# A change to a kernel

A Trainium2 kernel in Tile. Each change is traced through the code before it is run; then its result is given, and at the end why.

## The inputs

The reference program's inputs, by name, type and shape:

~~~text
x: float32 [16, 192, 56, 56]
L0_conv_Wk: float32 [192, 192]
L0_conv_Wv: float32 [192, 192]
L0_conv_Wr: float32 [192, 192]
L0_conv_Wo: float32 [192, 192]
L0_conv_ln_g: float32 [192]
L0_conv_ln_b: float32 [192]
L0_conv_w_decay: float32 [192]
L0_conv_u: float32 [192]
L1_conv_Wk: float32 [192, 192]
L1_conv_Wv: float32 [192, 192]
L1_conv_Wr: float32 [192, 192]
L1_conv_Wo: float32 [192, 192]
L1_conv_ln_g: float32 [192]
L1_conv_ln_b: float32 [192]
L1_conv_w_decay: float32 [192]
L1_conv_u: float32 [192]
L2_conv_Wk: float32 [192, 192]
L2_conv_Wv: float32 [192, 192]
L2_conv_Wr: float32 [192, 192]
L2_conv_Wo: float32 [192, 192]
L2_conv_ln_g: float32 [192]
L2_conv_ln_b: float32 [192]
L2_conv_w_decay: float32 [192]
L2_conv_u: float32 [192]
L3_conv_conv_w: float32 [192, 384]
L3_conv_conv_b: float32 [192]
L3_conv_bn_gamma: float32 [192]
L3_conv_bn_beta: float32 [192]
L3_conv_bn_mean: float32 [192]
L3_conv_bn_var: float32 [192]
~~~

## The kernel

This version passes the check below.

~~~python
from contextlib import ExitStack
import numpy as np
import concourse.bass as bass
import concourse.tile as tile
from concourse import mybir
from concourse._compat import with_exitstack
F32 = mybir.dt.float32
AF = mybir.ActivationFunctionType
ALU = mybir.AluOpType
P = 128
C = 192
H = 56
W = 56
T = H * W
CH = 224
NCH = T // CH
WCOLS = 448
SHIFT = 2 * W
NEG_INF = -1e38
EPS = 1e-5
NLAYERS = 3
TABLES = "natural_log_exp_and_others"
NPAR = 4
GAMMA_, BETA_, DECAY_, U_ = range(4)
CONVB, BNG, BNB, BNM, BNV = range(NPAR * NLAYERS, NPAR * NLAYERS + 5)
NVEC = NPAR * NLAYERS + 5
@with_exitstack
def kernel_body(ctx: ExitStack, tc: tile.TileContext, x, wproj, wconv, wconst, ones, vecs, out):
    nc = tc.nc
    V, S, G, PE = nc.vector, nc.scalar, nc.gpsimd, nc.tensor
    npairs = x.shape[0] // 2
    const = ctx.enter_context(tc.tile_pool(name="const", bufs=1))
    big = ctx.enter_context(tc.tile_pool(name="big", bufs=3))
    work = ctx.enter_context(tc.tile_pool(name="work", bufs=20))
    half = ctx.enter_context(tc.tile_pool(name="half", bufs=4))
    small = ctx.enter_context(tc.tile_pool(name="small", bufs=2))
    psum = ctx.enter_context(tc.tile_pool(name="psum", bufs=3, space=bass.MemoryType.PSUM))
    psvar = ctx.enter_context(tc.tile_pool(name="psvar", bufs=1, space=bass.MemoryType.PSUM))
    AC = slice(0, 3, 2)
    ngen = [0]
    def name(s):
        ngen[0] += 1
        return f"{s}_{ngen[0]}"
    def wtile(s, n=CH):
        return work.tile([P, 3, n], F32, tag="w", name=name(s))
    def pstile(s):
        return psum.tile([P, 3, 256], F32, tag="ps", name=name(s))
    def dram_parts(ap, pr, lo, n):
        b0, b1 = 2 * pr, 2 * pr + 1
        cols = slice(lo, lo + n)
        return [
            (slice(0, P), 0, ap[b0, 0:P, cols]),
            (slice(0, 64), 1, ap[b0, P:C, cols]),
            (slice(64, P), 1, ap[b1, P:C, cols]),
            (slice(0, P), 2, ap[b1, 0:P, cols]),
        ]
    def load_x(pr):
        xt = big.tile([P, 3, T], F32, tag="big", name=name("x"))
        n = T // 2
        for lo in range(0, T, n):
            for rows, j, d in dram_parts(x, pr, lo, n):
                nc.sync.dma_start(xt[rows, j, lo : lo + n], d)
        return xt
    x_cur = load_x(0)
    vec = const.tile([P, NVEC, 2], F32, tag="vec", name="vec")
    nc.scalar.dma_start(vec, vecs)
    gmat = const.tile([P, WCOLS], F32, tag="gmat", name="gmat")
    cmat = const.tile([P, WCOLS], F32, tag="cmat", name="cmat")
    nc.scalar.dma_start(gmat, wconst[0])
    nc.scalar.dma_start(cmat, wconst[1])
    one = const.tile([P, P], F32, tag="one", name="one")
    nc.scalar.dma_start(one, ones)
    wsb = []
    for l in range(NLAYERS):
        ws = []
        for i in range(4):
            w = const.tile([P, WCOLS], F32, tag=f"w{l}_{i}", name=f"w{l}_{i}")
            nc.scalar.dma_start(w, wproj[l, i])
            ws.append(w)
        wsb.append(ws)
    wcx = const.tile([P, WCOLS], F32, tag="wcx", name="wcx")
    wcj = const.tile([P, WCOLS], F32, tag="wcj", name="wcj")
    nc.scalar.dma_start(wcx, wconv[0])
    nc.scalar.dma_start(wcj, wconv[1])
    eps = const.tile([P, 1], F32, tag="eps", name="eps")
    G.memset(eps, EPS)
    def project(ps, terms, n):
        last = len(terms) - 1
        for j in (0, 2):
            rows = slice(0, 64) if j == 0 else slice(64, P)
            for i, (w, r) in enumerate(terms):
                PE.matmul(ps[:, j, :n], w[:, 0:P], r(slice(0, P), j), start=(i == 0), stop=False)
                PE.matmul(ps[:, j, :n], w[rows, C : C + P], r(rows, 1), start=False, stop=(i == last))
            if j == 0:
                for i, (w, r) in enumerate(terms):
                    PE.matmul(ps[:, 1, :n], w[:, C + P : WCOLS], r(slice(0, P), 1), start=(i == 0), stop=False)
                    PE.matmul(ps[0:64, 1, :n], w[:, P:C], r(slice(0, P), 0), start=False, stop=(i == last))
                    PE.matmul(ps[64:P, 1, :n], w[:, P:C], r(slice(0, P), 2), start=False, stop=(i == last))
    def of(t):
        return lambda rows, j: t[rows, j, :]
    def by_channel(fn):
        fn(AC, 0)
        fn(slice(1, 2), 1)
    def layer_params(l):
        b = NPAR * l
        w = const.tile([P, 2], F32, tag=f"dec{l}", name=f"dec{l}")
        nw = const.tile([P, 2], F32, tag=f"ndec{l}", name=f"ndec{l}")
        S.activation(nw, vec[:, b + DECAY_, :], AF.Exp)
        V.tensor_scalar(w, nw, -1.0, None, ALU.mult)
        wo = wsb[l][3]
        bt = small.tile([P, 3, 1], F32, tag="s3", name=name("lnb"))
        V.tensor_copy(bt[:, 0, :], vec[:, b + BETA_, 0:1])
        V.tensor_copy(bt[:, 1, :], vec[:, b + BETA_, 1:2])
        V.tensor_copy(bt[:, 2, :], vec[:, b + BETA_, 0:1])
        ps = pstile("pswob")
        project(ps, [(wo, of(bt))], 1)
        wob = const.tile([P, 2], F32, tag=f"wob{l}", name=f"wob{l}")
        V.tensor_copy(wob[:, 0:1], ps[:, 0, 0:1])
        V.tensor_copy(wob[:, 1:2], ps[:, 1, 0:1])
        V.tensor_scalar(wo[:, 0:C], wo[:, 0:C], vec[:, b + GAMMA_, 0:1], None, ALU.mult)
        V.tensor_scalar(wo[:, C:WCOLS], wo[:, C:WCOLS], vec[:, b + GAMMA_, 1:2], None, ALU.mult)
        return w, nw, vec[:, b + U_, :], wob
    def conv_params():
        inv = const.tile([P, 2], F32, tag="inv", name="inv")
        cb = const.tile([P, 2], F32, tag="cb", name="cb")
        tmp = const.tile([P, 2], F32, tag="cbt", name="cbt")
        S.activation(inv, vec[:, BNV, :], AF.Sqrt, bias=eps)
        V.reciprocal(inv, inv)
        V.tensor_mul(inv, inv, vec[:, BNG, :])
        V.tensor_sub(tmp, vec[:, CONVB, :], vec[:, BNM, :])
        V.tensor_mul(tmp, tmp, inv)
        V.tensor_add(cb, tmp, vec[:, BNB, :])
        return inv, cb
    params = [layer_params(l) for l in range(NLAYERS)]
    conv_inv, conv_bias = conv_params()
    def new_stats():
        return small.tile([P, 3, NCH, 6], F32, tag="stats", name=name("stats"))
    def chunk_stats(stats, xt, c):
        for j in range(3):
            V.bn_stats(stats[:, j, c, :], xt[:, j, c * CH : (c + 1) * CH])
    def group_norm(stats):
        mv = small.tile([P, 3, 2], F32, tag="mv", name=name("mv"))
        for j in range(3):
            V.bn_aggr(mv[:, j, :], stats[:, j, :, :].rearrange("p c s -> p (c s)"))
        ps = pstile("psgm")
        project(ps, [(gmat, lambda rows, j: mv[rows, j, 0:1])], 1)
        nm = small.tile([P, 3, 1], F32, tag="nm", name=name("nm"))
        V.tensor_scalar(nm, ps[:, :, 0:1], -1.0, None, ALU.mult)
        t = small.tile([P, 3, 1], F32, tag="gt", name=name("gt"))
        V.tensor_add(t, mv[:, :, 0:1], nm)
        V.tensor_mul(t, t, t)
        V.tensor_add(t, t, mv[:, :, 1:2])
        ps = pstile("psgv")
        project(ps, [(gmat, of(t))], 1)
        rstd = small.tile([P, 3, 1], F32, tag="rstd", name=name("rstd"))
        tc.keep_in_program_order(S.activation(rstd, ps[:, :, 0:1], AF.Sqrt, bias=eps))
        V.reciprocal(rstd, rstd)
        return nm, rstd
    def normalize(dst, xt, c, nm, rstd):
        for j in range(3):
            G.tensor_scalar(dst[:, j, :], xt[:, j, c * CH : (c + 1) * CH], nm[:, j, :], rstd[:, j, :], ALU.add, ALU.mult)
    class Chunk:
        pass
    def pipeline(chunks, stages):
        todo = []
        for c in chunks:
            s = Chunk()
            s.c, s.cols, s.prev = c, slice(c * CH, (c + 1) * CH), todo[-1] if todo else None
            todo.append(s)
        for step in range(len(todo) + max(lag for _, lag in stages)):
            for stage, lag in stages:
                if 0 <= step - lag < len(todo):
                    stage(todo[step - lag])
    def wkv_stages(prm, k, wv, fwd):
        w, nw, u, _ = prm
        if fwd:
            first, last, before, after = 0, CH, slice(0, CH), slice(1, CH + 1)
            order = slice(None, None, 1)
        else:
            first, last, before, after = CH, 0, slice(1, CH + 1), slice(0, CH)
            order = slice(None, None, -1)
        def scan(s, key, init, data0, data1, op0, op1):
            t = wtile(key, CH + 1)
            if s.prev is None:
                G.memset(t[:, :, first : first + 1], init)
                start = t[:, :, first : first + 1]
            else:
                start = getattr(s.prev, key)[:, :, last : last + 1]
                G.tensor_copy(t[:, :, first : first + 1], start)
            for j in range(3):
                V.tensor_tensor_scan(
                    t[:, j, after][:, order], data0(j), data1[:, j, :][:, order], start[:, j, :], op0, op1
                )
            setattr(s, key, t)
        def weights(s):
            kc = k[:, :, s.cols]
            scan(s, "o", NEG_INF, lambda j: w[:, j % 2 : j % 2 + 1].to_broadcast([P, CH]), kc, ALU.add, ALU.max)
            d = wtile("d")
            V.tensor_sub(d, kc, s.o[:, :, before])
            s.a2, s.b2, s.a, s.bw = wtile("a2"), wtile("b2"), wtile("a"), wtile("bw")
            def clamps(js, i):
                col = slice(i, i + 1)
                S.activation(s.a2[:, js, :], d[:, js, :], AF.Relu, bias=nw[:, col], scale=1.0)
                S.activation(s.b2[:, js, :], d[:, js, :], AF.Relu, bias=w[:, col], scale=-1.0)
                V.tensor_scalar(s.a[:, js, :], d[:, js, :], u[:, col], 0.0, ALU.add, ALU.max)
                V.tensor_scalar(s.bw[:, js, :], d[:, js, :], u[:, col], 0.0, ALU.add, ALU.min)
            by_channel(clamps)
            S.activation(s.a2, s.a2, AF.Exp, scale=-1.0)
            S.activation(s.b2, s.b2, AF.Exp, scale=-1.0)
            S.activation(s.a, s.a, AF.Exp, scale=-1.0)
            S.activation(s.bw, s.bw, AF.Exp)
        def sums(s):
            v_ps = pstile("vps")
            project(v_ps, [(wv, of(s.xn))], CH)
            v = v_ps[:, :, :CH]
            a2 = lambda j: s.a2[:, j, :][:, order]
            scan(s, "q", 0.0, a2, s.b2, ALU.mult, ALU.add)
            s.den = wtile("den")
            G.tensor_mul(s.den, s.a, s.q[:, :, before])
            G.tensor_add(s.den, s.den, s.bw)
            bv = wtile("bv")
            V.tensor_mul(bv, s.b2, v)
            s.num = wtile("num")
            V.tensor_mul(s.num, s.bw, v)
            scan(s, "p", 0.0, a2, bv, ALU.mult, ALU.add)
            V.tensor_mul(s.a, s.a, s.p[:, :, before])
            V.tensor_add(s.num, s.num, s.a)
        def inverse(s):
            s.inv = wtile("inv")
            S.activation(s.inv, s.den, AF.Ln)
            S.activation(s.inv, s.inv, AF.Exp, scale=-1.0)
            G.tensor_mul(s.den, s.den, s.inv)
        def minus_y(s, dst):
            V.tensor_mul(s.num, s.num, s.inv)
            V.scalar_tensor_tensor(dst, s.den, 2.0, s.num, ALU.subtract, ALU.mult)
        return weights, sums, inverse, minus_y
    def wkv_layer(l, xt, stats):
        _, _, _, wob = prm = params[l]
        wk, wv, wr, wo = wsb[l]
        nm, rstd = group_norm(stats)
        tc.keep_in_program_order(S.preload_act_table_set(TABLES))
        k = big.tile([P, 3, T], F32, tag="big", name=name("k"))
        yf = big.tile([P, 3, T], F32, tag="big", name=name("yf"))
        new = new_stats()
        def keys(s):
            s.xn = wtile("xn")
            normalize(s.xn, xt, s.c, nm, rstd)
            kps = pstile("kps")
            project(kps, [(wk, of(s.xn))], CH)
            S.activation(k[:, :, s.cols], kps[:, :, :CH], AF.Copy)
        weights, sums, inverse, minus_y = wkv_stages(prm, k, wv, True)
        def forward_out(s):
            minus_y(s, yf[:, :, s.cols])
        pipeline(
            range(NCH),
            [(keys, 0), (sums, 1), (inverse, 1), (forward_out, 1), (weights, 0)],
        )
        def gate(s):
            s.xn = wtile("xn")
            normalize(s.xn, xt, s.c, nm, rstd)
            rps = pstile("rps")
            project(rps, [(wr, of(s.xn))], CH)
            s.sg = wtile("sg")
            e = wtile("e")
            r = rps[:, :, :CH]
            S.activation(s.sg, r, AF.Relu, scale=-1.0)
            S.activation(e, r, AF.Abs)
            S.activation(e, e, AF.Exp, scale=-1.0)
            S.activation(e, e, AF.Ln, bias=1.0)
            G.tensor_add(s.sg, s.sg, e)
            S.activation(s.sg, s.sg, AF.Exp, scale=-1.0)
        weights, sums, inverse, minus_y = wkv_stages(prm, k, wv, False)
        def mix(s):
            h = s.inv
            minus_y(s, h)
            V.tensor_add(h, h, yf[:, :, s.cols])
            V.scalar_tensor_tensor(h, h, -0.5, s.sg, ALU.mult, ALU.mult)
            cps = pstile("cps")
            project(cps, [(cmat, of(h))], CH)
            s.hc = wtile("hc")
            S.activation(s.hc, cps[:, :, :CH], AF.Copy)
        def variance(s):
            sq = wtile("sq")
            G.tensor_mul(sq, s.hc, s.hc)
            vp = psvar.tile([P, 2, 512], F32, tag="var", name=name("var"))
            for i, rows in ((0, slice(0, 64)), (1, slice(64, P))):
                PE.matmul(vp[:, i, :CH], one, sq[:, 2 * i, :], start=True, stop=False)
                PE.matmul(vp[:, i, :CH], one[rows, :], sq[rows, 1, :], start=False, stop=True)
            ve = half.tile([P, 2, CH], F32, tag="h", name=name("ve"))
            s.rs = rs = half.tile([P, 2, CH], F32, tag="h", name=name("rs"))
            t = half.tile([P, 2, CH], F32, tag="h", name=name("nt"))
            S.activation(ve, vp[:, :, :CH], AF.Identity, bias=eps)
            S.activation(rs, ve, AF.Ln)
            S.activation(rs, rs, AF.Exp, scale=-0.5)
            G.tensor_mul(t, rs, rs)
            G.tensor_mul(t, t, ve)
            G.tensor_scalar(t, t, -0.5, 1.5, ALU.mult, ALU.add)
            G.tensor_mul(rs, rs, t)
        def project_out(s):
            ops = pstile("ops")
            project(ops, [(wo, of(s.hc))], CH)
            y, rs = wtile("y"), s.rs
            V.tensor_mul(y[:, AC, :], ops[:, AC, :CH], rs)
            V.tensor_mul(y[0:64, 1, :], ops[0:64, 1, :CH], rs[0:64, 0, :])
            V.tensor_mul(y[64:P, 1, :], ops[64:P, 1, :CH], rs[64:P, 1, :])
            def residual(js, i):
                V.scalar_tensor_tensor(
                    xt[:, js, s.cols], y[:, js, :], wob[:, i : i + 1], xt[:, js, s.cols], ALU.add, ALU.add
                )
            by_channel(residual)
            chunk_stats(new, xt, s.c)
        pipeline(
            reversed(range(NCH)),
            [(inverse, 1), (gate, 0), (variance, 2), (weights, 0), (sums, 0), (project_out, 2), (mix, 1)],
        )
        return new
    def graph_conv(pr, xt, xn, nm, rstd):
        for c in range(NCH):
            normalize(xn[:, :, c * CH : (c + 1) * CH], xt, c, nm, rstd)
        for c in range(NCH):
            lo = c * CH
            cols = slice(lo, lo + CH)
            m, ml = wtile("m"), wtile("ml")
            cuts = [(0, CH)] if 0 < c < NCH - 1 else [(0, SHIFT), (SHIFT, CH - SHIFT)]
            for off, n in cuts:
                up, dn = (lo + off - SHIFT) % T, (lo + off + SHIFT) % T
                V.tensor_max(m[:, :, off : off + n], xn[:, :, up : up + n], xn[:, :, dn : dn + n])
            xr = xn[:, :, cols].rearrange("p j (r w) -> p j r w", w=W)
            mr = ml.rearrange("p j (r w) -> p j r w", w=W)
            V.tensor_max(mr[:, :, :, 2 : W - 2], xr[:, :, :, 0 : W - 4], xr[:, :, :, 4:W])
            V.tensor_max(mr[:, :, :, 0:2], xr[:, :, :, W - 2 : W], xr[:, :, :, 2:4])
            V.tensor_max(mr[:, :, :, W - 2 : W], xr[:, :, :, W - 4 : W - 2], xr[:, :, :, 0:2])
            V.tensor_max(m, m, ml)
            V.tensor_max(m, m, xn[:, :, cols])
            G.tensor_sub(m, m, xn[:, :, cols])
            ps = pstile("cv")
            project(ps, [(wcx, lambda rows, j: xn[rows, j, cols]), (wcj, of(m))], CH)
            g = wtile("g")
            def gelu(js, i):
                S.activation(
                    g[:, js, :], ps[:, js, :CH], AF.Gelu,
                    bias=conv_bias[:, i : i + 1], scale=conv_inv[:, i : i + 1],
                )
            by_channel(gelu)
            V.tensor_add(xt[:, :, cols], xt[:, :, cols], g)
            if c % 2 == 1:
                for rows, j, dst in dram_parts(out, pr, lo - CH, 2 * CH):
                    nc.sync.dma_start(dst, xt[rows, j, lo - CH : lo + CH])
    for pr in range(npairs):
        xt = x_cur
        stats = new_stats()
        for c in range(NCH):
            chunk_stats(stats, xt, c)
        for l in range(NLAYERS):
            stats = wkv_layer(l, xt, stats)
        nm, rstd = group_norm(stats)
        xn = big.tile([P, 3, T], F32, tag="big", name=name("xn"))
        if pr + 1 < npairs:
            x_cur = load_x(pr + 1)
        graph_conv(pr, xt, xn, nm, rstd)
def _pack(w):
    z = np.zeros((P, WCOLS), w.dtype)
    z[:, 0:C] = w[0:P, :]
    z[0:64, C : C + P] = w[P:C, 0:P]
    z[64:P, C : C + P] = w[P:C, 0:P]
    z[0:64, C + P : C + P + 64] = w[P:C, P:C]
    z[64:P, C + P + 64 : WCOLS] = w[P:C, P:C]
    return z
def _column(v):
    return np.stack([v[0:P], np.concatenate([v[P:C], v[P:C]])], axis=1)
def _lay_out(inputs):
    x = np.asarray(inputs["x"])
    x = x.reshape(x.shape[0], C, T)
    layer = [{k: np.asarray(inputs[f"L{l}_conv_{k}"]) for k in ("Wk", "Wv", "Wr", "Wo", "ln_g", "ln_b", "w_decay", "u")} for l in range(NLAYERS)]
    conv = {k: np.asarray(inputs[f"L3_conv_{k}"]) for k in ("conv_w", "conv_b", "bn_gamma", "bn_beta", "bn_mean", "bn_var")}
    wproj = np.stack([np.stack([_pack(q[k].T) for k in ("Wk", "Wv", "Wr", "Wo")]) for q in layer])
    wconv = np.stack([_pack(conv["conv_w"][:, 0:C].T), _pack(conv["conv_w"][:, C : 2 * C].T)])
    cols = []
    for q in layer:
        cols += [_column(q[k]) for k in ("ln_g", "ln_b", "w_decay", "u")]
    cols += [_column(conv[k]) for k in ("conv_b", "bn_gamma", "bn_beta", "bn_mean", "bn_var")]
    vecs = np.stack(cols, axis=1)
    group = np.kron(np.eye(32), np.full((6, 6), 1.0 / 6)).astype(np.float32)
    centre = (np.eye(C) - 1.0 / C).astype(np.float32)
    wconst = np.stack([_pack(group), _pack(centre)])
    ones = np.full((P, P), 1.0 / C, np.float32)
    return {"x": x, "wproj": wproj, "wconv": wconv, "wconst": wconst, "ones": ones, "vecs": vecs}
def kernel(**inputs):
    import concourse.bacc as _bacc
    from concourse.bass_utils import run_bass_kernel_spmd as _run
    shape = tuple(np.asarray(inputs["x"]).shape)
    nc = _bacc.Bacc("TRN2", target_bir_lowering=False, num_devices=1)
    arrays, args = {}, []
    for key, a in _lay_out(inputs).items():
        a = np.ascontiguousarray(a)
        arrays[f"in_{key}_dram"] = a
        args.append(nc.dram_tensor(f"in_{key}_dram", a.shape, mybir.dt.from_np(a.dtype), kind="ExternalInput").ap())
    args.append(nc.dram_tensor("out_0_dram", (shape[0], C, T), F32, kind="ExternalOutput").ap())
    with tile.TileContext(nc) as tc:
        kernel_body(tc, *args)
    r = _run(nc, [arrays], core_ids=[0])
    return r.results[0]["out_0_dram"].reshape(shape)
~~~

## The check

Each version is built for the chip and then run in the instruction-level simulator with its race detector on. The run must end, and the outputs must be finite and agree with the reference within bounds. A version can fail by a data race, a semaphore race, a deadlock, NaN or inf, wrong values, a read of memory that it has not written, or a refusal by the build. The simulator fills memory that was never written with NaN and refuses most reads of bytes that still belong to an earlier tile. Tile gives a tile its slot at its first write; tiles of one tag take their slots in the order in which the code first writes them, while other ready work may be reordered; a deadlock over slots is found when the kernel is built.

## Change 1, to the kernel above

~~~diff
--- before.py
+++ after.py
@@ -5,6 +5,7 @@
 from concourse import mybir
 from concourse._compat import with_exitstack
 F32 = mybir.dt.float32
+I32 = mybir.dt.int32
 AF = mybir.ActivationFunctionType
 ALU = mybir.AluOpType
 P = 128
@@ -20,12 +21,20 @@
 EPS = 1e-5
 NLAYERS = 3
 TABLES = "natural_log_exp_and_others"
+L = 448
+NL = T // L
+FCOLS = 640
+GCOLS = 576
+SUM_MAX = 1e15
+EDGE_MIN = 1e-16
+UW_MIN, UW_MAX = -4.0, 16.0
+MEAN_MAX = 16.0
 NPAR = 4
 GAMMA_, BETA_, DECAY_, U_ = range(4)
 CONVB, BNG, BNB, BNM, BNV = range(NPAR * NLAYERS, NPAR * NLAYERS + 5)
 NVEC = NPAR * NLAYERS + 5
 @with_exitstack
-def kernel_body(ctx: ExitStack, tc: tile.TileContext, x, wproj, wconv, wconst, ones, vecs, out):
+def general_path(ctx: ExitStack, tc: tile.TileContext, x, wproj, wconv, wconst, ones, vecs, out):
     nc = tc.nc
     V, S, G, PE = nc.vector, nc.scalar, nc.gpsimd, nc.tensor
     npairs = x.shape[0] // 2
@@ -358,6 +367,429 @@
         if pr + 1 < npairs:
             x_cur = load_x(pr + 1)
         graph_conv(pr, xt, xn, nm, rstd)
+@with_exitstack
+def fast_path(ctx: ExitStack, tc: tile.TileContext, flag, x, wproj, wfold, wcfold, wconst, wgroup, sums, picks, vecs, out):
+    nc = tc.nc
+    V, S, G, PE = nc.vector, nc.scalar, nc.gpsimd, nc.tensor
+    npairs = x.shape[0] // 2
+    const = ctx.enter_context(tc.tile_pool(name="fconst", bufs=1))
+    wpool = ctx.enter_context(tc.tile_pool(name="fweights", bufs=1))
+    keep = ctx.enter_context(tc.tile_pool(name="fkeep", bufs=1))
+    work = ctx.enter_context(tc.tile_pool(name="fwork", bufs=6))
+    row = ctx.enter_context(tc.tile_pool(name="frow", bufs=2))
+    small = ctx.enter_context(tc.tile_pool(name="fsmall", bufs=2))
+    psum = ctx.enter_context(tc.tile_pool(name="fpsum", bufs=7, space=bass.MemoryType.PSUM))
+    psconst = ctx.enter_context(tc.tile_pool(name="fpsconst", bufs=1, space=bass.MemoryType.PSUM))
+    AC = slice(0, 3, 2)
+    LO, HI = slice(0, 64), slice(64, P)
+    ngen = [0]
+    def name(s):
+        ngen[0] += 1
+        return f"{s}_{ngen[0]}"
+    def wtile(s):
+        return work.tile([P, 3, L], F32, tag="w", name=name(s))
+    def bank(s):
+        return psum.tile([P, 512], F32, tag="ps", name=name(s))
+    def stile(s, n=1):
+        return small.tile([P, 3, n], F32, tag=s, name=name(s))
+    def by_channel(fn):
+        fn(AC, 0)
+        fn(slice(1, 2), 1)
+    def column(j):
+        return slice(j % 2, j % 2 + 1)
+    def load_x(pr):
+        tiles = []
+        b0, b1 = 2 * pr, 2 * pr + 1
+        for c in range(NL):
+            t = keep.tile([P, 3, L + 1], F32, tag=f"s{pr % 2}c{c}", name=name("x"))
+            cols = slice(c * L, (c + 1) * L)
+            nc.sync.dma_start(t[:, 0, 0:L], x[b0, 0:P, cols])
+            nc.sync.dma_start(t[LO, 1, 0:L], x[b0, P:C, cols])
+            nc.sync.dma_start(t[HI, 1, 0:L], x[b1, P:C, cols])
+            nc.sync.dma_start(t[:, 2, 0:L], x[b1, 0:P, cols])
+            tiles.append(t)
+        return tiles
+    x_next = load_x(0)
+    vec = const.tile([P, NVEC, 2], F32, tag="vec", name="fvec")
+    nc.scalar.dma_start(vec, vecs)
+    gmat = const.tile([P, GCOLS], F32, tag="gmat", name="fgmat")
+    nc.scalar.dma_start(gmat, wgroup)
+    ones = const.tile([P, 3, 32], F32, tag="sums", name="fsums")
+    nc.scalar.dma_start(ones, sums)
+    pick = const.tile([P, 3, P], F32, tag="picks", name="fpicks")
+    nc.scalar.dma_start(pick, picks)
+    wos = []
+    for l in range(NLAYERS):
+        w = const.tile([P, WCOLS], F32, tag=f"wo{l}", name=f"fwo{l}")
+        nc.scalar.dma_start(w, wproj[l, 3])
+        wos.append(w)
+    eps = const.tile([P, 1], F32, tag="eps", name="feps")
+    G.memset(eps, EPS)
+    eps4 = const.tile([P, 1], F32, tag="eps4", name="feps4")
+    G.memset(eps4, 4 * EPS)
+    def load_weights(l):
+        kv = wpool.tile([P, 2, FCOLS], F32, tag="kv", name=name("wkv"))
+        nc.scalar.dma_start(kv, wfold[l, :, 0:2, :])
+        r = wpool.tile([P, 1, FCOLS], F32, tag="r", name=name("wr"))
+        nc.scalar.dma_start(r, wfold[l, :, 2:3, :])
+        return kv, r
+    def packed(w):
+        return lambda j, k: {
+            (0, 0): w[:, 0:P], (2, 0): w[:, 0:P],
+            (0, 1): w[LO, C : C + P], (2, 1): w[HI, C : C + P],
+            (1, 1): w[:, C + P : WCOLS], (1, 0): w[:, P:C], (1, 2): w[:, P:C],
+        }[j, k]
+    def folded(w):
+        return lambda j, k: {
+            (0, 0): w[:, 0:P], (2, 0): w[:, C : C + P],
+            (0, 1): w[LO, 2 * C : 2 * C + P], (2, 1): w[HI, 2 * C : 2 * C + P],
+            (1, 1): w[:, 2 * C + P : FCOLS], (1, 0): w[:, P:C], (1, 2): w[:, C + P : 2 * C],
+        }[j, k]
+    def full_rows(w):
+        return lambda j, k: {
+            (0, 0): w[:, 0:P], (2, 0): w[:, 0:P],
+            (0, 1): w[:, C : C + P], (2, 1): w[:, C + P : C + 2 * P],
+            (1, 1): w[:, C + 2 * P : GCOLS], (1, 0): w[:, P:C], (1, 2): w[:, P:C],
+        }[j, k]
+    def project(ps, terms, n):
+        last = len(terms) - 1
+        for i, (w, r) in enumerate(terms):
+            PE.matmul(ps[0][:, :n], w(0, 0), r(slice(0, P), 0), start=(i == 0), stop=False)
+            PE.matmul(ps[2][:, :n], w(2, 0), r(slice(0, P), 2), start=(i == 0), stop=False)
+            PE.matmul(ps[0][:, :n], w(0, 1), r(LO, 1), start=False, stop=(i == last))
+            PE.matmul(ps[2][:, :n], w(2, 1), r(HI, 1), start=False, stop=(i == last))
+        project_rest(ps[1], terms, n)
+    def project_rest(ps, terms, n):
+        last = len(terms) - 1
+        for i, (w, r) in enumerate(terms):
+            PE.matmul(ps[:, :n], w(1, 1), r(slice(0, P), 1), start=(i == 0), stop=False)
+            PE.matmul(ps[LO, :n], w(1, 0), r(slice(0, P), 0), start=False, stop=(i == last))
+            PE.matmul(ps[HI, :n], w(1, 2), r(slice(0, P), 2), start=False, stop=(i == last))
+    def project_small(ps, w, r, n):
+        for j in (0, 2):
+            PE.matmul(ps[:, j * n : j * n + n], w(j, 0), r(slice(0, P), j), start=True, stop=False)
+            PE.matmul(ps[:, j * n : j * n + n], w(j, 1), r(slice(0, P), 1), start=False, stop=True)
+        project_rest(ps[:, n : 2 * n], [(w, r)], n)
+    def banks(s):
+        return [bank(s) for _ in range(3)]
+    def of(t):
+        return lambda rows, j: t[rows, j, :]
+    NOK = 2 * 3 * NL + 3
+    ok = const.tile([P, NOK], F32, tag="ok", name="fok")
+    G.memset(ok, 1.0)
+    def require(cols, value, limit, op):
+        t = small.tile([P, cols.stop - cols.start], F32, tag=f"t{cols.stop - cols.start}", name=name("req"))
+        V.tensor_scalar(t, value, limit, None, op)
+        V.tensor_tensor(ok[:, cols], ok[:, cols], t, ALU.min)
+    decays = psconst.tile([P, 2 * NLAYERS], F32, tag="decays", name="fdecays")
+    def layer_params(l):
+        b = NPAR * l
+        dec = decays[:, 2 * l : 2 * l + 2]
+        cc = const.tile([P, 2], F32, tag=f"cc{l}", name=f"fcc{l}")
+        edge = const.tile([P, 2], F32, tag=f"edge{l}", name=f"fedge{l}")
+        w = small.tile([P, 2], F32, tag="p2", name=name("w"))
+        S.activation(w, vec[:, b + DECAY_, :], AF.Exp)
+        S.activation(dec, w, AF.Exp, scale=-1.0)
+        S.activation(edge, w, AF.Exp, scale=-float(T))
+        uw = small.tile([P, 2], F32, tag="p2", name=name("uw"))
+        V.tensor_sub(uw, vec[:, b + U_, :], w)
+        require(slice(0, 2), uw, UW_MIN, ALU.is_ge)
+        require(slice(0, 2), uw, UW_MAX, ALU.is_le)
+        S.activation(cc, uw, AF.Exp)
+        V.tensor_scalar(cc, cc, -1.0, None, ALU.add)
+        wo = wos[l]
+        bt = stile("lnb")
+        for j in range(3):
+            V.tensor_copy(bt[:, j, :], vec[:, b + BETA_, column(j)])
+        ps = banks("pswob")
+        project(ps, [(packed(wo), of(bt))], 1)
+        wob = const.tile([P, 2], F32, tag=f"wob{l}", name=f"fwob{l}")
+        V.tensor_copy(wob[:, 0:1], ps[0][:, 0:1])
+        V.tensor_copy(wob[:, 1:2], ps[1][:, 0:1])
+        V.tensor_scalar(wo[:, 0:C], wo[:, 0:C], vec[:, b + GAMMA_, 0:1], None, ALU.mult)
+        V.tensor_scalar(wo[:, C:WCOLS], wo[:, C:WCOLS], vec[:, b + GAMMA_, 1:2], None, ALU.mult)
+        rest = small.tile([P, C], F32, tag="rest", name=name("rest"))
+        V.tensor_copy(rest[:, 0:P], wo[:, C : C + P])
+        V.tensor_copy(rest[LO, P:C], wo[LO, C + P : C + P + 64])
+        V.tensor_copy(rest[HI, P:C], wo[HI, C + P + 64 : WCOLS])
+        ps = banks("psctr")
+        project(ps, [(packed(cmat), lambda rows, j: rest[rows, :] if j == 1 else wo[rows, 0:C])], C)
+        V.tensor_copy(wo[:, 0:C], ps[0][:, 0:C])
+        V.tensor_copy(wo[:, C : C + P], ps[1][:, 0:P])
+        V.tensor_copy(wo[LO, C + P : C + P + 64], ps[1][LO, P:C])
+        V.tensor_copy(wo[HI, C + P + 64 : WCOLS], ps[1][HI, P:C])
+        return dec, cc, edge, wob, packed(wo)
+    def conv_params():
+        inv = const.tile([P, 2], F32, tag="inv", name="finv")
+        cb = const.tile([P, 2], F32, tag="cb", name="fcb")
+        tmp = const.tile([P, 2], F32, tag="cbt", name="fcbt")
+        S.activation(inv, vec[:, BNV, :], AF.Sqrt, bias=eps)
+        V.reciprocal(inv, inv)
+        V.tensor_mul(inv, inv, vec[:, BNG, :])
+        V.tensor_sub(tmp, vec[:, CONVB, :], vec[:, BNM, :])
+        V.tensor_mul(tmp, tmp, inv)
+        V.tensor_add(cb, tmp, vec[:, BNB, :])
+        return inv, cb
+    conv_inv, conv_bias = conv_params()
+    cmat = work.tile([P, 3, L], F32, tag="w", name="fcmat")[:, 0, :]
+    nc.scalar.dma_start(cmat, wconst[1])
+    params = [layer_params(l) for l in range(NLAYERS)]
+    def new_stats():
+        return small.tile([P, 3, NL, 6], F32, tag="stats", name=name("stats"))
+    def chunk_stats(stats, xs, c):
+        for j in range(3):
+            V.bn_stats(stats[:, j, c, :], xs[c][:, j, 0:L])
+    def group_norm(stats, xs, at):
+        mv = stile("mv", 2)
+        for j in range(3):
+            V.bn_aggr(mv[:, j, :], stats[:, j, :, :].rearrange("p c s -> p (c s)"))
+        t = stile("gt")
+        V.tensor_mul(t, mv[:, :, 0:1], mv[:, :, 0:1])
+        V.tensor_add(mv[:, :, 1:2], mv[:, :, 1:2], t)
+        ps = bank("psg")
+        project_small(ps, full_rows(gmat), of(mv), 2)
+        m = ps[:, 0:6].rearrange("p (j s) -> p j s", s=2)
+        nm = stile("nm")
+        V.tensor_scalar(nm, m[:, :, 0:1], -1.0, None, ALU.mult)
+        m2 = stile("m2")
+        V.tensor_mul(m2, nm, nm)
+        var = stile("var")
+        V.scalar_tensor_tensor(var, m2, -1.0, m[:, :, 1:2], ALU.mult, ALU.add)
+        V.tensor_scalar(var, var, EPS, None, ALU.add)
+        rstd = stile("rstd")
+        tc.keep_in_program_order(S.activation(rstd, var, AF.Ln))
+        tc.keep_in_program_order(S.activation(rstd, rstd, AF.Exp, scale=-0.5))
+        for c in at:
+            G.tensor_copy(xs[c][:, :, L : L + 1], nm)
+        V.tensor_mul(t, rstd, rstd)
+        V.tensor_mul(t, t, var)
+        V.tensor_scalar(t, t, -0.5, 1.5, ALU.mult, ALU.add)
+        V.tensor_mul(rstd, rstd, t)
+        V.scalar_tensor_tensor(var, var, MEAN_MAX, m2, ALU.mult, ALU.is_ge)
+        last = slice(2 * 3 * NL, 2 * 3 * NL + 3)
+        V.tensor_tensor(ok[:, last], ok[:, last], var[:, :, 0], ALU.min)
+        return rstd
+    def fold(eng, w, rstd):
+        eng.tensor_scalar(w[:, :, 0:C], w[:, :, 0:C], rstd[:, 0, :], None, ALU.mult)
+        eng.tensor_scalar(w[:, :, C : 2 * C], w[:, :, C : 2 * C], rstd[:, 2, :], None, ALU.mult)
+        eng.tensor_scalar(w[:, :, 2 * C : FCOLS], w[:, :, 2 * C : FCOLS], rstd[:, 1, :], None, ALU.mult)
+    def bias_column(ps, tag):
+        b = stile(tag)
+        for j in range(3):
+            V.tensor_copy(b[:, j, :], ps[j][:, L : L + 1])
+        return b
+    class Chunk:
+        pass
+    def pipeline(chunks, stages):
+        todo = []
+        for c in chunks:
+            s = Chunk()
+            s.c, s.prev = c, todo[-1] if todo else None
+            todo.append(s)
+        for step in range(len(todo) + max(lag for _, lag in stages)):
+            for stage, lag in stages:
+                if 0 <= step - lag < len(todo):
+                    stage(todo[step - lag])
+    def wkv_layer(l, pr, xs, stats, weights):
+        dec, cc, edge, wob, wo = params[l]
+        wkv, wr = weights
+        rstd = group_norm(stats, xs, (0, NL - 1))
+        fold(V, wkv, rstd)
+        fold(G, wr, rstd)
+        wk, wv, wg = folded(wkv[:, 0, :]), folded(wkv[:, 1, :]), folded(wr[:, 0, :])
+        new = new_stats()
+        acc = small.tile([P, 2, 3, NL], F32, tag="acc", name=name("acc"))
+        ek = [keep.tile([P, 3, L], F32, tag=f"ek{c}", name=name("ek")) for c in range(NL)]
+        ekv = [keep.tile([P, 3, L], F32, tag=f"ekv{c}", name=name("ekv")) for c in range(NL)]
+        yf = [keep.tile([P, 3, L + 1], F32, tag=f"s{(pr + 1) % 2}c{c}", name=name("yf")) for c in range(NL)]
+        bias = {}
+        def product(s, what, w, tag):
+            ps = banks(what)
+            n = L if s.prev is not None else L + 1
+            project(ps, [(w, lambda rows, j: xs[s.c][rows, j, 0:n])], n)
+            if s.prev is None:
+                bias[what] = bias_column(ps, tag)
+            return ps, bias[what]
+        def scan(s, key, data, order):
+            t = wtile(key)
+            last = L - 1 if order.step == 1 else 0
+            for j in range(3):
+                init = 0.0 if s.prev is None else getattr(s.prev, key)[:, j, last : last + 1]
+                V.tensor_tensor_scan(
+                    t[:, j, order], dec[:, column(j)].to_broadcast([P, L]), data[:, j, order], init, ALU.mult, ALU.add
+                )
+            setattr(s, key, t)
+        def bonus(dst, e, state):
+            by_channel(lambda js, i: V.scalar_tensor_tensor(
+                dst[:, js, 0:L], e[:, js, :], cc[:, i : i + 1], state[:, js, :], ALU.mult, ALU.add))
+        def invert(t):
+            S.activation(t, t, AF.Ln)
+            S.activation(t, t, AF.Exp, scale=-1.0)
+        ahead = slice(0, L, 1)
+        def keys(s):
+            ps, b = product(s, "kps", wk, "kb")
+            for j in range(3):
+                S.activation(
+                    ek[s.c][:, j, :], ps[j][:, 0:L], AF.Exp, bias=b[:, j, :], accum_out=acc[:, 0, j, s.c : s.c + 1]
+                )
+        def values(s):
+            ps, b = product(s, "vps", wv, "vb")
+            for j in range(3):
+                V.scalar_tensor_tensor(
+                    ekv[s.c][:, j, :], ps[j][:, 0:L], b[:, j, :], ek[s.c][:, j, :], ALU.add, ALU.mult
+                )
+        def forward_q(s):
+            scan(s, "q", ek[s.c], ahead)
+            s.den = wtile("den")
+            bonus(s.den, ek[s.c], s.q)
+            invert(s.den)
+        def forward_p(s):
+            scan(s, "p", ekv[s.c], ahead)
+            bonus(yf[s.c], ekv[s.c], s.p)
+        def forward_y(s):
+            G.tensor_mul(yf[s.c][:, :, 0:L], yf[s.c][:, :, 0:L], s.den)
+        pipeline(range(NL), [(keys, 0), (values, 0), (forward_q, 0), (forward_p, 0), (forward_y, 0)])
+        for edge_c, col in ((0, 0), (NL - 1, L - 1)):
+            t = stile("edge")
+            by_channel(lambda js, i: V.tensor_scalar(
+                t[:, js, :], ek[edge_c][:, js, col : col + 1], edge[:, i : i + 1], EDGE_MIN, ALU.mult, ALU.is_ge))
+            V.tensor_tensor(ok[:, 0:3], ok[:, 0:3], t[:, :, 0], ALU.min)
+        back = slice(None, None, -1)
+        def gate(s):
+            ps, b = product(s, "rps", wg, "rb")
+            if s.prev is None:
+                V.tensor_scalar(b, b, -1.0, None, ALU.mult)
+            s.sg = wtile("sg")
+            for j in range(3):
+                S.activation(
+                    s.sg[:, j, :], ps[j][:, 0:L], AF.Exp, bias=b[:, j, :], scale=-1.0,
+                    accum_out=acc[:, 1, j, s.c : s.c + 1],
+                )
+            S.activation(s.sg, s.sg, AF.Ln, bias=1.0)
+            S.activation(s.sg, s.sg, AF.Exp, scale=-1.0)
+        def backward_q(s):
+            scan(s, "q", ek[s.c], back)
+            bonus(ek[s.c], ek[s.c], s.q)
+            invert(ek[s.c])
+        def backward_p(s):
+            scan(s, "p", ekv[s.c], back)
+            bonus(ekv[s.c], ekv[s.c], s.p)
+        def mix(s):
+            s.h = yf[s.c][:, :, 0:L]
+            y = ekv[s.c]
+            G.tensor_mul(y, y, ek[s.c])
+            G.tensor_add(s.h, s.h, y)
+            G.tensor_mul(s.h, s.h, s.sg)
+        def norm(s):
+            sq = wtile("sq")
+            S.activation(sq, s.h, AF.Square)
+            st = bank("st")
+            for i, (t, a, b) in enumerate(((s.h, 0, 1), (s.h, 2, 2), (sq, 0, 1), (sq, 2, 2))):
+                PE.matmul(st[32 * i : 32 * i + 32, :L], ones[:, 0, :], t[:, a, :], start=True, stop=False)
+            for i, (t, a, b) in enumerate(((s.h, 0, 1), (s.h, 2, 2), (sq, 0, 1), (sq, 2, 2))):
+                PE.matmul(st[32 * i : 32 * i + 32, :L], ones[:, b, :], t[:, 1, :], start=False, stop=True)
+            rs = row.tile([P, L], F32, tag="rs", name=name("rs"))
+            S.activation(rs[HI, :], st[LO, :L], AF.Square)
+            V.tensor_sub(rs[HI, :], st[HI, :L], rs[HI, :])
+            S.activation(rs[HI, :], rs[HI, :], AF.Ln, bias=eps4[HI, :])
+            S.activation(rs[HI, :], rs[HI, :], AF.Exp, scale=-0.5)
+            for j in range(3):
+                ps = bank("rsb")
+                PE.matmul(ps[:, :L], pick[HI, j, :], rs[HI, :], start=True, stop=True)
+                V.tensor_mul(s.h[:, j, :], s.h[:, j, :], ps[:, :L])
+        def project_out(s):
+            ps = banks("ops")
+            project(ps, [(wo, of(s.h))], L)
+            for j in range(3):
+                xj = xs[s.c][:, j, 0:L]
+                V.scalar_tensor_tensor(xj, ps[j][:, 0:L], wob[:, column(j)], xj, ALU.add, ALU.add)
+            chunk_stats(new, xs, s.c)
+        pipeline(
+            reversed(range(NL)),
+            [(gate, 0), (backward_q, 0), (norm, 1), (backward_p, 0), (project_out, 1), (mix, 0)],
+        )
+        require(slice(0, 2 * 3 * NL), acc.rearrange("p a j c -> p (a j c)"), SUM_MAX, ALU.is_le)
+        return new
+    def graph_conv(pr, xs, stats, next_stats, x_next):
+        w = wpool.tile([P, 2, FCOLS], F32, tag="kv", name=name("wcv"))
+        nc.scalar.dma_start(w, wcfold)
+        rstd = group_norm(stats, xs, (0,))
+        V.tensor_sub(w[:, 0, :], w[:, 0, :], w[:, 1, :])
+        fold(V, w, rstd)
+        bias = stile("cvb")
+        def rolled(lo, n):
+            parts, off = [], 0
+            while off < n:
+                c, a = divmod((lo + off) % T, L)
+                k = min(n - off, L - a)
+                parts.append((off, c, a, k))
+                off += k
+            return parts
+        for c in range(NL):
+            xc = xs[c]
+            m, ml = work.tile([P, 3, L + 1], F32, tag="w", name=name("m")), wtile("ml")
+            up, dn = rolled(c * L - SHIFT, L), rolled(c * L + SHIFT, L)
+            cuts = sorted({o for o, _, _, _ in up + dn} | {L})
+            for a, b in zip(cuts, cuts[1:]):
+                (uc, ua), (dc, da) = [
+                    next((pc, pa + a - po) for po, pc, pa, pk in parts if po <= a < po + pk) for parts in (up, dn)
+                ]
+                V.tensor_max(m[:, :, a:b], xs[uc][:, :, ua : ua + b - a], xs[dc][:, :, da : da + b - a])
+            for j in range(3):
+                xr = xc[:, j, 0:L].rearrange("p (r w) -> p r w", w=W)
+                mr = ml[:, j, :].rearrange("p (r w) -> p r w", w=W)
+                V.tensor_max(mr[:, :, 2 : W - 2], xr[:, :, 0 : W - 4], xr[:, :, 4:W])
+                V.tensor_max(mr[:, :, 0:2], xr[:, :, W - 2 : W], xr[:, :, 2:4])
+                V.tensor_max(mr[:, :, W - 2 : W], xr[:, :, W - 4 : W - 2], xr[:, :, 0:2])
+            V.tensor_max(m[:, :, 0:L], m[:, :, 0:L], ml)
+            V.tensor_max(m[:, :, 0:L], m[:, :, 0:L], xc[:, :, 0:L])
+            n = L
+            if c == 0:
+                V.tensor_copy(m[:, :, L : L + 1], xc[:, :, L : L + 1])
+                n = L + 1
+            ps = banks("cv")
+            project(ps, [(folded(w[:, 0, :]), lambda rows, j: xc[rows, j, 0:n]), (folded(w[:, 1, :]), lambda rows, j: m[rows, j, 0:n])], n)
+            if c == 0:
+                for j in range(3):
+                    V.tensor_scalar(
+                        bias[:, j, :], ps[j][:, L : L + 1], conv_inv[:, column(j)], conv_bias[:, column(j)], ALU.mult, ALU.add
+                    )
+            g = ml
+            for j in range(3):
+                S.activation(g[:, j, :], ps[j][:, 0:L], AF.Gelu, bias=bias[:, j, :], scale=conv_inv[:, column(j)])
+            V.tensor_add(g, g, xc[:, :, 0:L])
+            b0, b1 = 2 * pr, 2 * pr + 1
+            cols = slice(c * L, (c + 1) * L)
+            nc.sync.dma_start(out[b0, 0:P, cols], g[:, 0, :])
+            nc.sync.dma_start(out[b0, P:C, cols], g[LO, 1, :])
+            nc.sync.dma_start(out[b1, P:C, cols], g[HI, 1, :])
+            nc.sync.dma_start(out[b1, 0:P, cols], g[:, 2, :])
+            if x_next is not None:
+                chunk_stats(next_stats, x_next, c)
+    stats = new_stats()
+    for c in range(NL):
+        chunk_stats(stats, x_next, c)
+    for pr in range(npairs):
+        xs = x_next
+        for l in range(NLAYERS):
+            stats = wkv_layer(l, pr, xs, stats, load_weights(l))
+        more = pr + 1 < npairs
+        x_next = load_x(pr + 1) if more else None
+        next_stats = new_stats() if more else None
+        graph_conv(pr, xs, stats, next_stats, x_next)
+        stats = next_stats
+    least = small.tile([P, 1], F32, tag="least", name="fleast")
+    V.tensor_reduce(least, ok, mybir.AxisListType.X, ALU.min)
+    ps = bank("psok")
+    PE.matmul(ps[0:32, 0:1], ones[:, 0, :], least, start=True, stop=True)
+    V.tensor_scalar(flag, ps[0:1, 0:1], (P - 0.5) / C, None, ALU.is_lt)
+def kernel_body(tc: tile.TileContext, x, wproj, wconv, wconst, ones, vecs, wfold, wcfold, wgroup, sums, picks, out):
+    with tc.tile_pool(name="flag", bufs=1) as pool:
+        flag = pool.tile([1, 1], I32, tag="flag", name="flag")
+        fast_path(tc, flag, x, wproj, wfold, wcfold, wconst, wgroup, sums, picks, vecs, out)
+        again = tc.nc.values_load(flag[0:1, 0:1], min_val=0, max_val=1)
+        with tc.If(again > 0):
+            general_path(tc, x, wproj, wconv, wconst, ones, vecs, out)
 def _pack(w):
     z = np.zeros((P, WCOLS), w.dtype)
     z[:, 0:C] = w[0:P, :]
@@ -366,6 +798,15 @@
     z[0:64, C + P : C + P + 64] = w[P:C, P:C]
     z[64:P, C + P + 64 : WCOLS] = w[P:C, P:C]
     return z
+def _pack_fold(w):
+    z = _pack(w)
+    return np.concatenate([z[:, 0:C], z], axis=1)
+def _pack_rows(w):
+    z = _pack(w)
+    a, b = z[:, C : C + P].copy(), z[:, C : C + P].copy()
+    a[64:P] = 0.0
+    b[0:64] = 0.0
+    return np.concatenate([z[:, 0:C], a, b, z[:, C + P : WCOLS]], axis=1)
 def _column(v):
     return np.stack([v[0:P], np.concatenate([v[P:C], v[P:C]])], axis=1)
 def _lay_out(inputs):
@@ -374,7 +815,10 @@
     layer = [{k: np.asarray(inputs[f"L{l}_conv_{k}"]) for k in ("Wk", "Wv", "Wr", "Wo", "ln_g", "ln_b", "w_decay", "u")} for l in range(NLAYERS)]
     conv = {k: np.asarray(inputs[f"L3_conv_{k}"]) for k in ("conv_w", "conv_b", "bn_gamma", "bn_beta", "bn_mean", "bn_var")}
     wproj = np.stack([np.stack([_pack(q[k].T) for k in ("Wk", "Wv", "Wr", "Wo")]) for q in layer])
-    wconv = np.stack([_pack(conv["conv_w"][:, 0:C].T), _pack(conv["conv_w"][:, C : 2 * C].T)])
+    wfold = np.stack([np.stack([_pack_fold(q[k].T) for k in ("Wk", "Wv", "Wr")], axis=1) for q in layer])
+    halves = [conv["conv_w"][:, 0:C].T, conv["conv_w"][:, C : 2 * C].T]
+    wconv = np.stack([_pack(h) for h in halves])
+    wcfold = np.stack([_pack_fold(h) for h in halves], axis=1)
     cols = []
     for q in layer:
         cols += [_column(q[k]) for k in ("ln_g", "ln_b", "w_decay", "u")]
@@ -384,7 +828,12 @@
     centre = (np.eye(C) - 1.0 / C).astype(np.float32)
     wconst = np.stack([_pack(group), _pack(centre)])
     ones = np.full((P, P), 1.0 / C, np.float32)
-    return {"x": x, "wproj": wproj, "wconv": wconv, "wconst": wconst, "ones": ones, "vecs": vecs}
+    sums = np.zeros((P, 3, 32), np.float32)
+    sums[:, 0, :] = sums[0:64, 1, :] = sums[64:P, 2, :] = 1.0 / C
+    picks = np.zeros((P, 3, P), np.float32)
+    picks[64, 0, :] = picks[64, 1, 0:64] = picks[96, 1, 64:P] = picks[96, 2, :] = 1.0
+    return {"x": x, "wproj": wproj, "wconv": wconv, "wconst": wconst, "ones": ones, "vecs": vecs,
+            "wfold": wfold, "wcfold": wcfold, "wgroup": _pack_rows(group), "sums": sums, "picks": picks}
 def kernel(**inputs):
     import concourse.bacc as _bacc
     from concourse.bass_utils import run_bass_kernel_spmd as _run
~~~

### Trace

1. Hunks in order.
- `I32` is added.
- Constants: `L = 448`, `NL = 7`, `FCOLS`, `GCOLS`, guard limits.
- `kernel_body` is renamed `general_path`.
- New `fast_path`: SBUF pools `fconst, fweights, fkeep, fwork(6), frow(2), fsmall(2)`, PSUM pools `fpsum(7)`, `fpsconst(1)`. The new `kernel_body` runs it, loads `flag`, and runs `general_path` under `tc.If`.
- Host: `_pack_fold`, `_pack_rows`.
- Host: `wfold`, `wcfold`.
- Host: `wgroup`, `sums`, `picks`. The dict order matches the new argument order.

2. SBUF per partition, tiles rounded to 32 B.
- `fkeep`: 14 × 5408 (3·449·4 = 5388) + 14 × 5376 = 150976.
- `fwork`: 6 × 5408 = 32448. `fweights`: 5120 + 2560 = 7680. `frow`: 3584.
- `fconst`: 160 + 2304 + 384 + 1536 + 5376 + 64 + 192 + 288 + 96 = 10400.
- `fsmall`: 2 × (768 + 512 + 192 + 192 + 15·32) = 4288. `flag`: 32.

The total is 209408. The Trainium skill, "SBUF — State Buffer", gives about 208 KiB usable, which leaves about 3,400 B. The fast pools close when `fast_path` returns, so `general_path` shares SBUF only with `flag`.

3. PSUM. 7 + 1 = 8 banks; the widest matmul is `n = L + 1 = 449`, under 512. A backward step writes `rps`×3, `st`, `rsb`×3, `ops`×3 in that order. Each tile's readers need only earlier tiles and no group holds more than 3 banks, so seven slots give no cycle.

4. Can six `w` slots lock? Forward, chunk c: `q(c-1)`, `p(c-1)`, `q(c)`, `den(c)`, `p(c)` make 5. Backward, the write order is `sg(c), q(c), sq(c-1), p(c)`; `sg(c-1)` was freed by `mix` one step earlier. With `q(c-1)` and `p(c-1)` the peak is 6, and `q(c-1)` frees at the scan of `q(c)`. `cmat` holds one slot only through `layer_params`.

5. Single-slot tags. Pair 0 keeps `x` in `s0c*`, and `yf` takes `s1c*`, last read in `project_out`. `load_x(1)` takes `s1c*` after layer 2. Pair 1's `yf` takes `s0c*` after `graph_conv(0)` has finished reading them. `kv` is last read in `values`, `r` in `gate`, both ahead of the next load in program order.

6. Column L, which the DMAs never write. `product` reads `0:L+1` only when `s.prev is None`: chunk 0 forward, chunk 6 backward. `G.tensor_copy(xs[c][:, :, L : L + 1], nm)` with `at = (0, NL - 1)` writes both. `graph_conv` reads it for c = 0 only, with `at = (0,)`, and copies it to `m[:, :, L]` before the matmul. `yf` is touched only as `0:L`. All 42 `acc` columns come from `accum_out` in `keys` and `gate`; `ok` is memset.

7. Accumulation bits. The Trainium skill, "PSUM — Partial Sum Buffer", says a start clears the bank on the quadrants written, and warns against different row tiles in one bank.
- `project`: the LO tile goes to `ps[0]`, the HI tile to `ps[2]`, separate banks, each with one start.
- `project_small`: one bank, columns 0:2, 4:6, 2:4. Each group ends before the next start, clearing leaves data in place, and `full_rows` keeps K = 128.
- `st`: four starts on partitions 0, 32, 64, 96, one quadrant each, so no start clears another group.

8. Operands. The scan takes one PSUM tensor (`dec`), as do `values`, `tensor_sub` on `st[HI]` and the `rsb` multiply. The GpSimd lines touch `eps, eps4, ok, xs, nm, wr, rstd, yf, den, ek, ekv, sg`, all SBUF. `decays` is written as fp32. `pick[HI]` and `rs[HI]` both start at partition 64. `S.activation(rs[HI, :], st[LO, :L], AF.Square)` reads partitions 0–63 and writes 64–127; the Trainium skill does not say whether ScalarE may shift so. That stays an open risk.

9. Folding. `_pack_fold` gives columns 0:192 for image b0, 192:384 for b1, 384:640 for rows 128–191. `fold` scales them by `rstd[:,0]`, `rstd[:,2]`, `rstd[:,1]`, and `folded` picks the matching ranges. Column L holds −mean, so the bias is W·rstd·(−mean), the old normalisation.

10. WKV. The old form is (P₋₁ + e^{u+k}v)/(Q₋₁ + e^{u+k}). Multiplying both parts by dec gives p + (e^{u−w} − 1)·ekv over q + (e^{u−w} − 1)·ek. That is `cc` from `uw = u − w` and `bonus`. Since q ≥ ek and cc > −1, `Ln` sees a positive value. `backward_q` overwrites `ek` after `values` and the edge test have read it, and `mix` uses it as the inverse. The carry column is 447 forward and 0 backward. The gate bias is negated once, at chunk 6.

11. Layer norm. `h` is twice the old value, and `eps4` compensates: (4var + 4eps)^−½ = rs/2. Quadrants 0 and 1 of `st` hold the means of b0 and b1, quadrants 2 and 3 the mean squares. So `rs[64]` belongs to b0 and `rs[96]` to b1, as `picks` selects. Centring moves into `wo`: `rest` rebuilds rows 128–191 in both halves, the product with `cmat` goes back to the same blocks, and `wob` is formed before the gamma scaling.

12. Graph conv. (wcx − wcj)·xn + wcj·max equals the old sum, and max commutes with a positive per-channel scale. For c = 0, `up` is (0, 6, 336, 112), (112, 0, 0, 336) and `dn` is (0, 0, 112, 336), (336, 1, 0, 112); cuts are 0, 112, 336, 448. For c = 3 the same cuts use chunks 2, 3, 4. For c = 6, `dn` wraps to chunk 0. `xs` stays unmodified because the sum goes to `g`.

13. Flag. With all checks 1 the matmul gives 128/192, above 127.5/192, so `flag` is 0; one failing partition gives 127/192 and `flag` 1. The input values are not given, so either branch may run. A large decay makes `edge` zero, which is finite and triggers the fallback. Then `out` is stored twice. The `If` body is scheduled as a discrete unit and its stores come after three layers; the waits Tile emits at that boundary are not in the printed lines.

14. Weighing. No fault certain on every schedule was found. Possible faults, in the order met: a build refusal over the partition-shifting `Square`, the `st` output at partition 96 or the margin of about 3,400 B; then an ordering report on `out` if the fallback runs; then error from dropping the Newton steps in `invert` and `norm`. The riskiest new access is the read of column L in `product`, closed by the `G.tensor_copy(..., nm)` over `at`. The forecast is a pass.

Verdict before the run: it passes the check (chance of passing: 66 in 100).

### Result

The version passed the check. It also gave the right result on a Trainium2 chip.

## Why change 1 passed

A near version failed with a data race:

~~~text
PsumBankConflict: PSUM bank conflict (core 0): PE WRITE(psg_49_341) and the earlier PE WRITE(psg_49_341) both use PSUM bank 5, partitions 0-31, and nothing orders them: the earlier instruction is PE instruction #44 and engine PE is only synchronized with PE instructions through #42. PSUM collision: two Tensor Engine matmuls from different row tiles (stationary operands at SBUF partitions 0 and 64, tiling mode 64x128) write the same PSUM bank quadrant (partitions 0-127 and 0-127) without ordering. The PE array runs different row tiles of one tiling mode concurrently; on trn2 this is NRT error 1004 (PSUM_COLLISION) at 4 or more fp32 columns per matmul and silently wrong sums at 1-2 columns.
[cut]
~~~

From that version to this one (the hunks that bear on the fault; 5 others are left out):

~~~diff
--- before.py
+++ after.py
@@ -25,4 +25,5 @@
 NL = T // L
 FCOLS = 640
+GCOLS = 576
 SUM_MAX = 1e15
 EDGE_MIN = 1e-16
@@ -411,6 +413,6 @@
     vec = const.tile([P, NVEC, 2], F32, tag="vec", name="fvec")
     nc.scalar.dma_start(vec, vecs)
-    gmat = const.tile([P, WCOLS], F32, tag="gmat", name="fgmat")
-    nc.scalar.dma_start(gmat, wconst[0])
+    gmat = const.tile([P, GCOLS], F32, tag="gmat", name="fgmat")
+    nc.scalar.dma_start(gmat, wgroup)
     ones = const.tile([P, 3, 32], F32, tag="sums", name="fsums")
     nc.scalar.dma_start(ones, sums)
@@ -444,4 +446,10 @@
             (1, 1): w[:, 2 * C + P : FCOLS], (1, 0): w[:, P:C], (1, 2): w[:, C + P : 2 * C],
         }[j, k]
+    def full_rows(w):
+        return lambda j, k: {
+            (0, 0): w[:, 0:P], (2, 0): w[:, 0:P],
+            (0, 1): w[:, C : C + P], (2, 1): w[:, C + P : C + 2 * P],
+            (1, 1): w[:, C + 2 * P : GCOLS], (1, 0): w[:, P:C], (1, 2): w[:, P:C],
+        }[j, k]
     def project(ps, terms, n):
         last = len(terms) - 1
@@ -459,7 +467,7 @@
             PE.matmul(ps[HI, :n], w(1, 2), r(slice(0, P), 2), start=False, stop=(i == last))
     def project_small(ps, w, r, n):
-        for j, rows in ((0, LO), (2, HI)):
+        for j in (0, 2):
             PE.matmul(ps[:, j * n : j * n + n], w(j, 0), r(slice(0, P), j), start=True, stop=False)
-            PE.matmul(ps[:, j * n : j * n + n], w(j, 1), r(rows, 1), start=False, stop=True)
+            PE.matmul(ps[:, j * n : j * n + n], w(j, 1), r(slice(0, P), 1), start=False, stop=True)
         project_rest(ps[:, n : 2 * n], [(w, r)], n)
     def banks(s):
@@ -539,5 +548,5 @@
         V.tensor_add(mv[:, :, 1:2], mv[:, :, 1:2], t)
         ps = bank("psg")
-        project_small(ps, packed(gmat), of(mv), 2)
+        project_small(ps, full_rows(gmat), of(mv), 2)
         m = ps[:, 0:6].rearrange("p (j s) -> p j s", s=2)
         nm = stile("nm")
@@ -793,4 +802,10 @@
     z = _pack(w)
     return np.concatenate([z[:, 0:C], z], axis=1)
+def _pack_rows(w):
+    z = _pack(w)
+    a, b = z[:, C : C + P].copy(), z[:, C : C + P].copy()
+    a[64:P] = 0.0
+    b[0:64] = 0.0
+    return np.concatenate([z[:, 0:C], a, b, z[:, C + P : WCOLS]], axis=1)
 def _column(v):
     return np.stack([v[0:P], np.concatenate([v[P:C], v[P:C]])], axis=1)
~~~

The weak place is `project_small`, which puts all three column groups of the group-norm product (0:2, 4:6, 2:4) into one bank, `bank("psg")`. The Trainium skill, "PSUM — Partial Sum Buffer", says two TensorE writes from different row tiles must not use one bank and quadrant at once. The message agrees and gives silently wrong sums at 1–2 columns; here `n` is 2.

The near version looped over `((0, LO), (2, HI))` with `packed(gmat)`, whose operands `w[LO, C : C + P]` and `w[HI, C : C + P]` start at partitions 0 and 64, as the message reports for `psg_49_341`. Those two matmuls are the pair, as no other matmul into `psg` has a half-height stationary operand; 3 × 2 × 7 = 42 matmuls of `layer_params` come before them. The race detector did not count the full-height matmul between them as ordering them.

This version reads `r(slice(0, P), 1)` against `full_rows(gmat)`, so every matmul into `psg` uses 128 rows. `a[64:P] = 0.0` and `b[0:64] = 0.0` in `_pack_rows` cancel the other image's rows, and the sums stay the same.

The original `project` has the same half-height matmuls. Its `[P, 3, 256]` tile spans two banks, with `j = 0` in the first and `j = 2` in the second. The fast `project` gives them `ps[0]` and `ps[2]`.

The trace in hindsight. Step 7 decided it: "`full_rows` keeps K = 128" closes the row-tile collision, though the zeroed halves in `_pack_rows` went unchecked. The SBUF total recounts to 209408 B, with about 3,400 B left. Step 14 named column L as the riskiest access, whereas the near run points to the shared `psg` bank. The passes settle that the partition-shifting `Square`, the `st` output at partition 96 and the space margin are accepted. They settle the values of the fast path, the dropped Newton steps among them, only if the fallback did not run, because `general_path` would store `out` again. Step 13 rested on waits at the `tc.If` boundary that are not printed. No run shows whether the fallback executed, so the ordering of the second stores to `out` stays open.

To carry over. When a change packs several matmul outputs into one PSUM bank, list the start partition and row count of each stationary operand. Half-height operands at partitions 0 and 64, in one tiling mode, whose outputs share a bank and quadrant need a cure such as a wait or an explicit drain between them, separate banks, or zero-padded weights over all 128 rows.
